# A change to a kernel

A Trainium2 kernel in Tile for eight cores. Each change is traced through the code before it is run; then its result is given, and at the end why.

## The inputs

From the reference program:

~~~python
kernel_name = 'mk_seq_postln_d1_jaxref_r4_3b8f8a'
~~~

The reference program's inputs, by name, type and shape, before any split over the cores:

~~~text
L0_attn_hidden_states: bfloat16 [8, 512, 512]
L0_attn_in_proj_w: bfloat16 [2048, 512]
L0_attn_conv_w: bfloat16 [1024, 4]
L0_attn_conv_b: bfloat16 [1024]
L0_attn_x_proj_w: bfloat16 [64, 1024]
L0_attn_dt_proj_w: bfloat16 [1024, 32]
L0_attn_dt_proj_b: bfloat16 [1024]
L0_attn_A_log: bfloat16 [1024, 16]
L0_attn_D: bfloat16 [1024]
L0_attn_out_proj_w: bfloat16 [512, 1024]
L0_ffn_gate_w: bfloat16 [8, 512]
L0_ffn_expert_w: bfloat16 [8, 512, 512]
L0_ffn_expert_b: bfloat16 [8, 512]
~~~

## The kernel

This version passes the check below.

~~~python
from concourse import mybir
import concourse.bass as bass
F32 = mybir.dt.float32
BF = mybir.dt.bfloat16
FH = mybir.dt.float16
AF = mybir.ActivationFunctionType
ALU = mybir.AluOpType
AX = ("core_a", "core_b", "hbm")
T = 128
NCH = 4
M = 8
NS = 16
NG = NCH * M * 4
NPE = 8
def input_shard_spec():
    return {
        "L0_attn_hidden_states": (AX, None, None),
        "L0_ffn_expert_w": (AX, None, None),
        "L0_attn_out_proj_w": (None, AX),
    }
def kernel(tc, ins, outs):
    nc = tc.nc
    PS = bass.MemoryType.PSUM
    g = {k.split("_", 2)[2] if k.startswith("L0_attn") or k.startswith("L0_ffn") else k: v for k, v in ins.items()}
    hid, w_in, conv_w, conv_b = g["hidden_states"], g["in_proj_w"], g["conv_w"], g["conv_b"]
    w_x, w_dt, b_dt, A_log, D_, w_o = g["x_proj_w"], g["dt_proj_w"], g["dt_proj_b"], g["A_log"], g["D"], g["out_proj_w"]
    gate_w, ew, eb = g["gate_w"], g["expert_w"], g["expert_b"]
    out = outs[0]
    groups = [list(range(8))]
    NPM = 4
    from contextlib import ExitStack
    with ExitStack() as st:
        pool = lambda name, bufs, **k: st.enter_context(tc.tile_pool(name=name, bufs=bufs, **k))
        cst = pool("cst", 1)
        stg = pool("stg", 2)
        wk = pool("wk", 2)
        wk1 = pool("wk1", 1)
        wk3 = pool("wk3", 3)
        dr = pool("dr", 2, space=bass.MemoryType.DRAM)
        pA = pool("pA", 1, space=PS)
        pB = pool("pB", 7 - 1 - NPM, space=PS)
        pY = pool("pY", 1, space=PS)
        pM = pool("pM", NPM, space=PS)
        st.enter_context(tc.manual_schedule(engines=None))
        x_sb = cst.tile([128, NCH, 512], BF, name="x_sb")
        ident = cst.tile([128, 128], BF, name="ident")
        identh = cst.tile([128, 128], FH, name="identh")
        ones = cst.tile([128, T], BF, name="ones")
        cw16 = cst.tile([128, M, 5], BF, name="cw16")
        cw = cst.tile([128, M, 5], F32, name="cw")
        smallw = wk3.tile([128, 2048], BF, name="h")
        xpn = smallw[:, 0:1024]
        dtn = smallw[:, 1024:2048].rearrange("p (m k) -> p m k", m=M)
        al = cst.tile([128, M, NS], BF, name="al")
        A32 = cst.tile([128, M, NS], F32, name="A32")
        D16 = cst.tile([128, M], BF, name="D16")
        gwn = wk3.tile([128, 512], BF, name="te")
        ebp = cst.tile([128, 512], BF, name="ebp")
        bias1 = cst.tile([128, 1], F32, name="bias1")
        g16 = cst.tile([128, 128], BF, name="g16")
        wT = cst.tile([128, 4, 2048], BF, name="wT")
        wall = cst.tile([128, 8, 5, 512], BF, name="wall")
        Dw = cst.tile([128, M, 5, 128], BF, name="Dw")
        DA = cst.tile([128, M, NPE, 128], BF, name="DA")
        DD = cst.tile([128, M, 128], BF, name="DD")
        xpT = cst.tile([128, M, 128], BF, name="xpT")
        dtT = cst.tile([128, 1024], BF, name="dtT")
        gwT = cst.tile([128, 4, 128], BF, name="gwT")
        hl = cst.tile([128, M, NS], BF, name="hl")
        NDA = 8
        dAb = [cst.tile([128, 4, T], F32, name=f"dA{i}") for i in range(NDA)]
        py4 = pY.tile([128, 4, T], F32, name="py4")
        wxs = stg.tile([128, 8, 512], BF, name="stg")
        wzs = stg.tile([128, 8, 512], BF, name="stg")
        nc.sync.dma_start(out=x_sb[:, 0, :], in_=hid[0, 0:128, :])
        def ld_wx(i):
            nc.sync.dma_start(out=wxs[:, 2 * i:2 * i + 2, :], in_=w_in[256 * i:256 * i + 256, :].rearrange("(m p) k -> p m k", p=128))
        for i in range(4):
            ld_wx(i)
        nc.scalar.dma_start(out=cw16[:, :, 0:4], in_=conv_w[:, :].rearrange("(m p) k -> p m k", p=128))
        nc.scalar.dma_start(out=cw16[:, :, 4:5], in_=conv_b[:].rearrange("(m p o) -> p m o", p=128, o=1))
        nc.scalar.dma_start(out=al[:], in_=A_log[:, :].rearrange("(m p) n -> p m n", p=128))
        nc.gpsimd.memset(ident[:], 1.0)
        nc.gpsimd.affine_select(out=ident[:], in_=ident[:], pattern=[[-1, 128]], compare_op=ALU.is_equal, fill=0.0, base=0, channel_multiplier=1)
        nc.gpsimd.memset(bias1[:], 1.0)
        nc.gpsimd.affine_select(out=bias1[:], in_=bias1[:], pattern=[[0, 1]], compare_op=ALU.is_equal, fill=0.0, base=-32, channel_multiplier=1)
        nc.vector.memset(smallw[:], 0.0)
        nc.vector.memset(ones[:], 1.0)
        nc.vector.memset(gwn[:], 0.0)
        nc.vector.memset(ebp[:], 0.0)
        nc.vector.memset(g16[:], 0.0)
        for i in range(NDA):
            nc.vector.memset(dAb[i][:, :, 0:1], 0.0)
        nc.sync.dma_start(out=xpn[0:32, :], in_=w_x[0:32, :])
        nc.sync.dma_start(out=xpn[64:80, :], in_=w_x[48:64, :])
        nc.sync.dma_start(out=xpn[96:112, :], in_=w_x[32:48, :])
        nc.sync.dma_start(out=dtn[:, :, 0:32], in_=w_dt[:, :].rearrange("(m p) k -> p m k", p=128))
        nc.sync.dma_start(out=dtn[:, :, 32:33], in_=b_dt[:].rearrange("(m p o) -> p m o", p=128, o=1))
        for i in range(2):
            nc.sync.dma_start(out=wzs[:, 4 * i:4 * i + 4, :], in_=w_in[1024 + 512 * i:1536 + 512 * i, :].rearrange("(m p) k -> p m k", p=128))
        nc.sync.dma_start(out=D16[:], in_=D_[:].rearrange("(m p) -> p m", p=128))
        nc.sync.dma_start(out=x_sb[:, 1:4, :], in_=hid[0, 128:512, :].rearrange("(c p) k -> p c k", p=128))
        nc.sync.dma_start(out=gwn[0:8, :], in_=gate_w[:, :])
        alt = [0]
        only = {"p": None}
        def pmt(dt=F32, shape=(4, 128)):
            if only["p"]:
                p, nm = only["p"]
                return p.tile([128, *shape], dt, name=nm)
            if wide[0]:
                alt[0] = (alt[0] + 1) % 7
                p, nm = [(pM, "pm"), (pB, "pb"), (pM, "pm"), (pA, "pa"), (pM, "pm"), (pB, "pb"), (pM, "pm")][alt[0]]
                return p.tile([128, *shape], dt, name=nm)
            return pM.tile([128, *shape], dt, name="pm")
        wide = [True]
        def acopy(d, s):
            nc.scalar.copy(d, s)
        def vcopy(d, s):
            nc.vector.tensor_copy(d, s)
        def transpose4(dst, srcs, ev, dt=BF):
            p = pmt(dt)
            for j, s in enumerate(srcs):
                nc.tensor.transpose(p[:, j, :], s, (ident if dt == BF else identh)[:])
            ev(dst, p[:])
        def load_exp_ln(sid=6):
            nc.scalar.add_instruction(mybir.InstLoadActFuncSet(name=nc.get_next_instruction_name(), act_func_set_id=sid, engine=mybir.EngineType.Activation))
        def prep_w(half, m, ev):
            src = wzs if half else wxs
            mm = half * 8 + m
            transpose4(wT[:, :, mm * 128:(mm + 1) * 128], [src[:, m, kt * 128:(kt + 1) * 128] for kt in range(4)], ev)
        def prep_Dw(hf):
            for m, k in [(m, k) for m in range(hf * 4, hf * 4 + 4) for k in range(4)] + [(m, 4) for m in range(hf * 4, hf * 4 + 4)]:
                if True:
                    nc.vector.tensor_scalar(out=Dw[:, m, k, :], in0=ident[:], scalar1=cw[:, m, k:k + 1], scalar2=None, op0=ALU.mult)
        def prep_Dw_p(hf):
            sl = slice(hf * 4, hf * 4 + 4)
            nc.gpsimd.tensor_tensor(out=Dw[:, sl], in0=ident[:].unsqueeze(1).unsqueeze(1).to_broadcast([128, 4, 5, 128]),
                                    in1=cw16[:, sl].unsqueeze(3).to_broadcast([128, 4, 5, 128]), op=ALU.mult)
        def prep_xpT(hf, ev):
            transpose4(xpT[:, hf * 4:hf * 4 + 4, :], [xpn[:, (hf * 4 + j) * 128:(hf * 4 + j + 1) * 128] for j in range(4)], ev)
        def prep_dtT(hf, ev):
            transpose4(dtT[:, hf * 512:(hf + 1) * 512].rearrange("p (j d) -> p j d", j=4), [dtn[:, hf * 4 + j, :] for j in range(4)], ev)
        def prep_DA_v(m):
            for i in range(NPE):
                n = i + 4 * (i // 4)
                nc.vector.tensor_scalar(out=DA[:, m, i, :], in0=ident[:], scalar1=A32[:, m, n:n + 1], scalar2=None, op0=ALU.mult)
        def prep_DA_p(m):
            for i in range(2):
                nc.gpsimd.tensor_tensor(out=DA[:, m, 4 * i:4 * i + 4, :], in0=ident[:].unsqueeze(1).to_broadcast([128, 4, 128]),
                                        in1=A32[:, m, 8 * i:8 * i + 4].unsqueeze(2).to_broadcast([128, 4, 128]), op=ALU.mult)
        def prep_DD():
            nc.gpsimd.tensor_tensor(out=DD[:], in0=ident[:].unsqueeze(1).to_broadcast([128, M, 128]),
                                    in1=D16[:].unsqueeze(2).to_broadcast([128, M, 128]), op=ALU.mult)
        own = {}
        def own_load():
            own["n"] = stg.tile([128, 8, 512], BF, name="stg")
            nc.sync.dma_start(out=own["n"][:, 0:4, :], in_=ew[0].rearrange("(a p) k -> p a k", p=128))
            nc.sync.dma_start(out=own["n"][:, 4, :].rearrange("p (a k) -> p a k", a=4), in_=w_o[:, :].rearrange("(a p) k -> p a k", p=128))
            nc.sync.dma_start(out=ebp[0:8, :], in_=eb[:, :])
            own["t"] = stg.tile([128, 8, 512], BF, name="stg")
        def own_T(i):
            n, t = own["n"], own["t"]
            if i < 4:
                srcs = [n[:, a, i * 128:(i + 1) * 128] for a in range(4)]
            else:
                srcs = [n[:, 4, a * 128:(a + 1) * 128] for a in range(4)]
            transpose4(t[:, i, :].rearrange("p (a o) -> p a o", a=4), srcs, vcopy)
        def own_send():
            with tc.collective(replica_groups=groups, shared_outs=[wall[:]], sems=1) as cc:
                (recv,) = cc.sems
                inc = cc.remote_dma_broadcast_einops(wall[:], own["t"][:, 0:5, :], remote_sem=recv, repeat="R p a f -> S p R a f")
                cc.wait_inc(recv, inc, acquire=[wall[:]])
        def prep_gate():
            transpose4(gwT[:], [gwn[:, kt * 128:(kt + 1) * 128] for kt in range(4)], acopy)
        S = [dict() for _ in range(NCH)]
        def pro_xT(c):
            s = S[c]
            s["xT"] = wk.tile([128, 4, T], BF, name="xT")
            transpose4(s["xT"][:], [x_sb[:, c, kt * 128:(kt + 1) * 128] for kt in range(4)], acopy)
            s["xin"] = wk.tile([128, M, 3 + T], FH, name="xin")
            if c == 0:
                nc.gpsimd.memset(s["xin"][:, :, 0:3], 0.0)
            else:
                nc.gpsimd.tensor_copy(s["xin"][:, :, 0:3], S[c - 1]["xin"][:, :, T:T + 3])
        def mm_w(c, p, j, m):
            for kt in range(4):
                nc.tensor.matmul(p[:, j, :], wT[:, kt, m * 128:(m + 1) * 128], S[c]["xT"][:, kt, :], start=(kt == 0), stop=(kt == 3))
        def pro_in(c, i, ev=acopy):
            s = S[c]
            hf, j = i // 4, i % 4
            if j == 0:
                s["pin"] = pmt()
            mm_w(c, s["pin"], j, i)
            if j == 3:
                ev(s["xin"][:, hf * 4:hf * 4 + 4, 3:3 + T], s["pin"][:])
        def pro_conv(c, m):
            s = S[c]
            hf, j = m // 4, m % 4
            if j == 0:
                s["pc", hf] = pmt()
            p = s["pc", hf]
            for k in range(4):
                nc.tensor.matmul(p[:, j, :], Dw[:, m, k, :], s["xin"][:, m, k:k + T], start=(k == 0), stop=False)
            nc.tensor.matmul(p[:, j, :], Dw[:, m, 4, :], ones[:], start=False, stop=True)
        def pro_z(c, i):
            s = S[c]
            hf, j = i // 4, i % 4
            if j == 0:
                s["pz", hf] = pmt()
            mm_w(c, s["pz", hf], j, 8 + i)
            if i == 0:
                s["sz"] = wk.tile([128, M, T], FH, name="sz")
            if j == 3:
                acopy(s["sz"][:, hf * 4:hf * 4 + 4, :], s["pz", hf][:])
        def silu_x(c, hf):
            s = S[c]
            if hf == 0:
                s["xc"] = wk.tile([128, M, T], FH, name="xc")
            nc.scalar.activation(s["xc"][:, hf * 4:hf * 4 + 4, :], s["pc", hf][:], AF.Silu)
        def silu_z(c):
            sz = S[c]["sz"]
            nc.scalar.activation(sz[:], sz[:], AF.Silu)
        def pro_silu(c):
            silu_x(c, 0)
            silu_x(c, 1)
            silu_z(c)
            load_exp_ln()
        def pro_xp(c):
            s = S[c]
            xc = s["xc"]
            p = pmt(F32, (512,))
            s["pxp"] = p
            for m in range(M):
                nc.tensor.matmul(p[:, 0:T], xpT[:, m, :], xc[:, m, :], start=(m == 0), stop=(m == M - 1))
        def pro_xp2(c):
            s = S[c]
            xc, p = s["xc"], s["pxp"]
            for m in range(M):
                nc.tensor.matmul(p[:, T:T + NS], xc[:, m, :], xpT[:, m, 96:112], start=(m == 0), stop=(m == M - 1))
            s["dtC"] = wk.tile([128, T], BF, name="dtC")
            s["BT"] = wk.tile([128, NS], F32, name="BT")
            if c == 0:
                nc.vector.tensor_scalar(out=s["dtC"][:], in0=p[:, 0:T], scalar1=bias1[:], scalar2=None, op0=ALU.add)
                nc.vector.tensor_copy(s["BT"][:], p[:, T:T + NS])
            else:
                nc.scalar.activation(s["dtC"][:], p[:, 0:T], AF.Identity, bias=bias1[:])
                nc.scalar.copy(s["BT"][:], p[:, T:T + NS])
            cd = dr.tile([NS, T], BF, name="cd")
            nc.sync.dma_start(out=cd[:], in_=s["dtC"][64:80, :])
            s["Cb"] = wk.tile([128, NS, T], BF, name="Cb")
            nc.sync.dma_start(out=s["Cb"][:], in_=cd[:].partition_broadcast(128))
        def pro_Bd(c, q):
            s = S[c]
            if q == 0:
                s["Bd"] = wk.tile([128, NS, T], BF, name="Bd")
            if c == 0:
                for n in range(4 * q, 4 * q + 4):
                    nc.vector.tensor_scalar(out=s["Bd"][:, n, :], in0=ident[:], scalar1=s["BT"][:, n:n + 1], scalar2=None, op0=ALU.mult)
            else:
                nc.gpsimd.tensor_tensor(out=s["Bd"][:, 4 * q:4 * q + 4, :], in0=ident[:].unsqueeze(1).to_broadcast([128, 4, 128]),
                                        in1=s["BT"][:, 4 * q:4 * q + 4].unsqueeze(2).to_broadcast([128, 4, 128]), op=ALU.mult)
        def pro_dt(c, hf):
            s = S[c]
            if hf == 0:
                s["dl"] = wk.tile([128, M, T], BF, name="dl")
            p = pmt()
            for j in range(4):
                m = hf * 4 + j
                nc.tensor.matmul(p[:, j, :], dtT[:, m * 128:(m + 1) * 128], s["dtC"][:], start=True, stop=True)
            a = wk.tile([128, 4, T], F32, name="spa")
            nc.scalar.activation(a[:], p[:], AF.Abs)
            nc.scalar.activation(a[:], a[:], AF.Exp, scale=-1.0)
            nc.scalar.activation(a[:], a[:], AF.Ln, bias=1.0)
            s["spp", hf] = (p, a)
        def pro_sp(c, hf):
            s = S[c]
            p, a = s["spp", hf]
            sl = slice(hf * 4, hf * 4 + 4)
            nc.vector.scalar_tensor_tensor(out=s["dl"][:, sl, :], in0=p[:], scalar=0.0, in1=a[:], op0=ALU.max, op1=ALU.add)
            u = wk.tile([128, 4, T], BF, name="u")
            nc.vector.tensor_tensor(out=u[:], in0=s["dl"][:, sl, :], in1=s["xc"][:, sl, :], op=ALU.mult)
            s["u", hf] = u
            if hf == 1:
                s["uready"] = True
        def pro_u(c, hf):
            s = S[c]
            if hf == 0:
                s["uT"] = wk.tile([128, 1024], BF, name="uT")
            transpose4(s["uT"][:, hf * 512:(hf + 1) * 512].rearrange("p (j d) -> p j d", j=4), [s["u", hf][:, j, :] for j in range(4)], acopy)
        def pro_da0(c):
            s = S[c]
            e = wk1.tile([128, M, NS], F32, name="e0")
            nc.gpsimd.tensor_tensor(out=e[:], in0=A32[:], in1=s["dl"][:, :, 0:1].to_broadcast([128, M, NS]), op=ALU.mult)
            s["e0"] = e
        def pro_da0b(c):
            s = S[c]
            e = s["e0"]
            s["da0"] = wk1.tile([128, M, NS], F32, name="da0")
            nc.scalar.activation(s["da0"][:], e[:], AF.Exp)
        gt = {}
        def on_pe(G):
            return G % 2 == 0
        def g_pa(G):
            c, m, q = G // 32, (G // 4) % 8, G % 4
            s = S[c]
            pa = pA.tile([128, 4, T], F32, name="pa")
            for j in range(4):
                nc.tensor.matmul(pa[:, j, :], DA[:, m, 2 * q + j, :], s["dl"][:, m, :], start=True, stop=True)
            s["pa", m, q] = pa
        def g_exp(G):
            c, m, q = G // 32, (G // 4) % 8, G % 4
            dA = dAb[G % NDA]
            if on_pe(G):
                nc.scalar.activation(dA[:, :, 1:], S[c]["pa", m, q][:, :, 1:], AF.Exp)
            else:
                for j in range(4):
                    n = 4 * q + j
                    nc.scalar.activation(dA[:, j, 1:], S[c]["dl"][:, m, 1:], AF.Exp, scale=A32[:, m, n:n + 1])
        def g_pb(G):
            c, m, q = G // 32, (G // 4) % 8, G % 4
            s = S[c]
            pb = pB.tile([128, 4, T], F32, name="pb")
            nc.tensor.matmul(pb[:].rearrange("p a t -> p (a t)"), s["uT"][:, m * 128:(m + 1) * 128],
                             s["Bd"][:, 4 * q:4 * q + 4, :].rearrange("p a t -> p (a t)"), start=True, stop=(c == 0))
            if c > 0:
                nc.tensor.matmul(pb[:, :, 0], ident[:], gt[c, m][:, 4 * q:4 * q + 4], start=False, stop=True)
            s["pb", m, q] = pb
        def g_gt(c, m):
            if 0 < c < NCH:
                gt[c, m] = wk3.tile([128, NS], BF, name="gt")
                nc.gpsimd.tensor_tensor(out=gt[c, m][:], in0=S[c]["da0"][:, m, :], in1=hl[:, m, :], op=ALU.mult)
        def g_scan(G):
            c, m, q = G // 32, (G // 4) % 8, G % 4
            s = S[c]
            if q == 0:
                s["h", m] = wk3.tile([128, NS, T], BF, name="h")
            nc.vector.tensor_tensor_scan(s["h", m][:, 4 * q:4 * q + 4, :].rearrange("p a t -> p (a t)"),
                                         dAb[G % NDA][:].rearrange("p a t -> p (a t)"), s["pb", m, q][:].rearrange("p a t -> p (a t)"),
                                         0.0, ALU.mult, ALU.add)
        def g_prod(G):
            c, m, q = G // 32, (G // 4) % 8, G % 4
            s = S[c]
            h = s["h", m]
            if G >= NG - 2:
                if G == NG - 2:
                    s["pr", m, 3] = wk3.tile([128, 8, T], BF, name="pr")
                eng, sl = (nc.gpsimd, slice(0, 4)) if G == NG - 2 else (nc.vector, slice(4, 8))
                eng.tensor_tensor(out=s["pr", m, 3][:, sl, :], in0=h[:, 4 * q:4 * q + 4, :], in1=s["Cb"][:, 4 * q:4 * q + 4, :], op=ALU.mult)
                return
            pr = wk3.tile([128, 8, T], BF, name="pr")
            k = 4 * (q - 1)
            nc.gpsimd.tensor_tensor(out=pr[:], in0=h[:, k:k + 8, :], in1=s["Cb"][:, k:k + 8, :], op=ALU.mult)
            s["pr", m, q] = pr
            if q == 3 and c + 1 < NCH:
                nc.gpsimd.tensor_copy(hl[:, m, :], h[:, :, T - 1])
        def g_py(G, half):
            c, m, q = G // 32, (G // 4) % 8, G % 4
            s = S[c]
            py = py4[:, m % 4, :]
            if q == 1 and half == 0:
                nc.tensor.matmul(py, DD[:, m, :], s["xc"][:, m, :], start=True, stop=False)
            for j in range(4 * half, 4 * half + 4):
                nc.tensor.matmul(py, ident[:], s["pr", m, q][:, j, :], start=False, stop=(q == 3 and j == 7))
        def g_gate(c, m):
            s = S[c]
            if m == 0:
                s["yg"] = wk.tile([128, M, T], BF, name="yg")
            nc.vector.tensor_tensor(out=s["yg"][:, m, :], in0=py4[:, m % 4, :], in1=s["sz"][:, m, :], op=ALU.mult)
        def ln_stats(src, eps=1e-5):
            st6 = wk1.tile([128, 6], F32, name="st6")
            mv = wk1.tile([128, 2], F32, name="mv")
            rs = wk.tile([128, 2], F32, name="rs")
            ve = wk.tile([128, 2], F32, name="ve")
            nc.vector.bn_stats(st6[:], src)
            nc.vector.bn_aggr(mv[:], st6[:])
            nc.vector.tensor_scalar(out=ve[:, 0:1], in0=mv[:, 1:2], scalar1=eps, scalar2=None, op0=ALU.add)
            nc.vector.tensor_scalar(out=ve[:, 1:2], in0=mv[:, 0:1], scalar1=-1.0, scalar2=None, op0=ALU.mult)
            return rs, ve
        def ln_apply(dst, src, rsve):
            rs, ve = rsve
            nc.scalar.activation(rs[:, 0:1], ve[:, 0:1], AF.Ln)
            nc.scalar.activation(rs[:, 0:1], rs[:, 0:1], AF.Exp, scale=-0.5)
            nc.scalar.activation(rs[:, 1:2], ve[:, 1:2], AF.Copy, scale=rs[:, 0:1])
            nc.scalar.activation(dst, src, AF.Identity, bias=rs[:, 1:2], scale=rs[:, 0:1])
        def epi_out(c, i):
            s = S[c]
            if i == 0:
                s["po"] = pmt(F32, (512,)) if c < NCH - 1 else pB.tile([128, 512], F32, name="pb")
                nc.tensor.matmul(s["po"][:], ident[:], x_sb[:, c, :], start=True, stop=False)
            for m in ((0, 1), (2, 3, 4), (5, 6, 7), (2, 3, 4, 5), (6,), (7,))[i]:
                nc.tensor.matmul(s["po"][:], s["yg"][:, m, :], wall[:, m, 4, :], start=False, stop=(m == M - 1))
        def epi_ln1(c):
            s = S[c]
            s["rs1"] = ln_stats(s["po"][:])
        def epi_ln1b(c):
            s = S[c]
            s["x1"] = wk1.tile([128, 512], FH, name="x1")
            ln_apply(s["x1"][:], s["po"][:], s["rs1"])
        def epi_x1T(c):
            s = S[c]
            s["x1T"] = wk1.tile([128, 4, T], FH, name="x1T")
            transpose4(s["x1T"][:], [s["x1"][:, kt * 128:(kt + 1) * 128] for kt in range(4)], acopy, FH)
        def epi_gate1(c):
            s = S[c]
            p = pmt(F32, (512,))
            for kt in range(4):
                nc.tensor.matmul(p[:, 0:8], s["x1T"][:, kt, :], gwT[:, kt, 0:8], start=(kt == 0), stop=(kt == 3))
            s["plg"] = p
        def epi_gate1b(c):
            s = S[c]
            p = s["plg"]
            lg = wk1.tile([128, 8], F32, name="lg")
            nc.vector.tensor_copy(lg[:], p[:, 0:8])
            t8 = wk1.tile([128, 8], F32, name="t8")
            nc.vector.max(t8[:], lg[:])
            nm = wk1.tile([128, 1], F32, name="nm")
            nc.vector.tensor_scalar(out=nm[:], in0=t8[:, 0:1], scalar1=-1.0, scalar2=None, op0=ALU.mult)
            e8 = wk1.tile([128, 8], F32, name="e8")
            s["gate"] = (lg, t8, e8, nm)
        def epi_gate1c(c):
            lg, t8, e8, nm = S[c]["gate"]
            nc.scalar.activation(e8[:], lg[:], AF.Exp, bias=nm[:])
        def epi_gate2(c):
            s = S[c]
            lg, t8, e8, nm = s["gate"]
            ge = wk.tile([128, 8], F32, name="ge")
            sm = wk1.tile([128, 1], F32, name="sm")
            nc.vector.scalar_tensor_tensor(out=ge[:], in0=lg[:], scalar=t8[:, 1:2], in1=e8[:], op0=ALU.is_ge, op1=ALU.mult, accum_out=sm[:])
            nc.vector.reciprocal(sm[:], sm[:])
            nc.vector.tensor_scalar(out=ge[:], in0=ge[:], scalar1=sm[:], scalar2=None, op0=ALU.mult)
            s["ge"] = ge
            nc.vector.tensor_copy(g16[:, 0:8], ge[:])
        def epi_gate3(c):
            s = S[c]
            pt = pmt(BF)
            nc.tensor.transpose(pt[:, 0, :], g16[:], ident[:])
            s["gT"] = wk1.tile([128, 128], BF, name="gT")
            nc.scalar.copy(s["gT"][:], pt[:, 0, :])
        def epi_moe_mm(c, e, half=None):
            s = S[c]
            if half != 1:
                s["pe", e] = pmt(F32, (512,))
            for kt in (range(4) if half is None else range(2 * half, 2 * half + 2)):
                nc.tensor.matmul(s["pe", e][:], s["x1T"][:, kt, :], wall[:, e, kt, :], start=(kt == 0), stop=(kt == 3))
        def epi_moe_ev(c, e):
            s = S[c]
            if e in DVE_E:
                if e == 1:
                    s["acc"] = wk1.tile([128, 512], FH, name="acc")
                nc.vector.scalar_tensor_tensor(out=s["acc"][:], in0=s["pe", e][:], scalar=s["ge"][:, e:e + 1],
                                               in1=(s["x1"] if e == 1 else s["acc"])[:], op0=ALU.mult, op1=ALU.add)
            else:
                te = wk3.tile([128, 512], BF, name="te")
                nc.scalar.activation(te[:], s["pe", e][:], AF.Copy, scale=s["ge"][:, e:e + 1])
                s["te", e] = te
        def epi_moe_pf(c, alone=False):
            s = S[c]
            s["pf"] = pmt(F32, (512,))
            nc.tensor.matmul(s["pf"][:], s["gT"][:], ebp[:], start=True, stop=alone)
        def epi_moe_acc(c, e):
            s = S[c]
            if e == 7:
                nc.tensor.matmul(s["pf"][:], identh[:], s["acc"][:], start=False, stop=True)
            elif e not in DVE_E:
                nc.tensor.matmul(s["pf"][:], ident[:], s["te", e][:], start=False, stop=False)
        def epi_fin(c):
            s = S[c]
            s["rs2"] = ln_stats(s["pf"][:])
        def epi_finb(c):
            s = S[c]
            rs = s["rs2"]
            s["res"] = wk1.tile([128, 512], BF, name="res")
            ln_apply(s["res"][:], s["pf"][:], rs)
        def epi_send(c):
            s = S[c]
            ev = stg.tile([128, 8, 512], BF, name="stg")
            with tc.collective(replica_groups=groups, shared_outs=[ev[:]], sems=1) as cc:
                (recv,) = cc.sems
                inc = cc.remote_dma_broadcast_einops(ev[:], s["res"][:], remote_sem=recv, repeat="R p f -> S p R f")
                cc.wait_inc(recv, inc, acquire=[ev[:]])
            s["ev"] = ev
        def epi_store(c):
            nc.sync.dma_start(out=out[:, c * 128:(c + 1) * 128, :].rearrange("r p f -> p r f"), in_=S[c]["ev"][:])
        def U(cost, gap, f, *a, act=0.0, ps=0, need=0, tag=None, after=()):
            def run():
                f(*a)
            run.nm = getattr(f, '__name__', '') + str(a)
            run.head = False
            ch = a[0] if a else 0
            run.act, run.ps, run.need, run.tag, run.after = act, ps, max(need, ps), tag and (ch, tag), [((ch, t), lag) for t, lag in after]
            return (cost, gap, run)
        def four(i, act=0.43):
            return dict(ps={0: 1, 3: -1}.get(i % 4, 0), act=act if i % 4 == 3 else 0.0)
        def pro_phase1(c):
            L = [U(264, 0, pro_xT, c, act=0.43, need=1)]
            L += [U(264, 2 if i == 0 else 0, pro_in, c, i, **four(i)) for i in range(8)]
            L += [U(330, 0, pro_conv, c, i, ps=int(i % 4 == 0)) for i in range(4)]
            L += [U(264, 0, pro_z, c, i, **four(i)) for i in range(8)]
            L += [U(330, 0, pro_conv, c, i, ps=int(i % 4 == 0)) for i in range(4, 8)]
            return L
        def pro_phase2(c):
            A = [U(528, 2, pro_xp, c, ps=1), U(528, 0, pro_xp2, c, act=0.3, ps=-1), U(264, 2, pro_dt, c, 0, act=1.4, ps=1), U(264, 0, pro_dt, c, 1, act=1.4, ps=1),
                 U(0, 3, pro_sp, c, 0, ps=-1), U(0, 0, pro_sp, c, 1, ps=-1), U(0, 0, pro_da0, c), U(0, 3, pro_da0b, c, act=0.2)]
            B = [U(0, 0, pro_Bd, c, 0), U(264, 1, pro_u, c, 0, act=0.43, need=1), U(0, 0, pro_Bd, c, 1), U(264, 0, pro_u, c, 1, act=0.43, need=1),
                 U(0, 0, pro_Bd, c, 2), U(0, 0, pro_Bd, c, 3)]
            return A, B
        def weave(A, B):
            out_ = []
            na, nb = len(A), len(B)
            ib = 0
            for ia, a in enumerate(A):
                out_.append(a)
                while ib * na < (ia + 1) * nb and ib < nb:
                    out_.append(B[ib])
                    ib += 1
            return out_ + B[ib:]
        def epi_units(c):
            def ev(e):
                return U(0, 0, epi_moe_ev, c, e, act=0.0 if e in DVE_E else 0.52, ps=-1, tag=f"ev{e}", after=((f"mm{e}", 1), ("g2", 1)))
            def mm(e):
                return [U(530, 0, epi_moe_mm, c, e, 0, ps=1, after=(("xt", 0),)), U(530, 0, epi_moe_mm, c, e, 1, tag=f"mm{e}")]
            L = [U(800, 0, epi_out, c, 0, ps=1), U(800, 0, epi_out, c, 1), U(800, 0, epi_out, c, 2, tag="o"),
                 U(0, 0, epi_ln1, c, tag="ls", after=(("o", 1),)), U(0, 0, epi_ln1b, c, act=0.95, ps=-1, tag="ln", after=(("ls", 1),)),
                 U(264, 0, epi_x1T, c, act=0.43, need=1, tag="xt", after=(("ln", 0),)),
                 U(100, 0, epi_gate1, c, ps=1, tag="g1", after=(("xt", 0),)), *mm(0),
                 U(0, 0, epi_gate1b, c, ps=-1, tag="g1b", after=(("g1", 1),)), *mm(1),
                 U(0, 0, epi_gate1c, c, act=0.2, tag="g1c", after=(("g1b", 1),)), U(0, 0, epi_gate2, c, tag="g2", after=(("g1c", 0.5),)),
                 U(60, 0, epi_gate3, c, act=0.15, need=1, tag="g3", after=(("g2", 1),)), U(264, 0, epi_moe_pf, c, ps=1, after=(("g3", 0.2),))]
            for e in range(8):
                L.append(ev(e))
                if e + 2 < 8:
                    L += mm(e + 2)
                if e > 0 and (e - 1) not in DVE_E:
                    L.append(U(264, 0, epi_moe_acc, c, e - 1, after=((f"ev{e-1}", 0),)))
            L += [U(264, 0, epi_moe_acc, c, 7, tag="acc", after=(("ev7", 1),)), U(0, 0, epi_fin, c, tag="fs", after=(("acc", 1),)), U(0, 0, epi_finb, c, act=0.95, ps=-1, tag="fin", after=(("fs", 1),)),
                  U(0, 0, epi_send, c, tag="send", after=(("fin", 1),)), U(0, 0, epi_store, c, after=(("send", 4),))]
            for i in range(7):
                L[i][2].head = True
            return L
        def pro_list(c):
            L = []
            P1 = pro_phase1(c + 1) if c + 1 < NCH else []
            if c == 0:
                pw = [U(264, 0, prep_w, 1, m, vcopy, need=1) for m in range(8)]
                L += [U(264, 0, pro_dt, 0, 1, act=1.4, ps=1), P1.pop(0)] + pw[0:3] + [U(0, 1, pro_sp, 0, 1, ps=-1), U(264, 1, pro_u, 0, 1, act=0.43, need=1)]
                L += pw[3:]
                L += [U(264, 1 if i == 0 else 0, pro_z, 0, i, **four(i)) for i in range(8)] + P1[0:8]
                P1 = P1[8:]
                L.append(U(0, "hole3", lambda: [silu_z(0), load_exp_ln(), S[0].update(zdone=True)]))
                L.append(U(0, 0, own_load))
            if c + 1 == NCH:
                return L
            A, B = pro_phase2(c + 1)
            if c > 0:
                P1 = P1[:13] + [U(0, "s8", lambda: None)] + P1[13:]
            L += P1 + [U(0, "hole4", pro_silu, c + 1, ps=-2)]
            L += A + (B if c > 0 else weave(B, [U(264, 0, own_T, i, need=1) for i in range(5)] + [U(264, 0, prep_gate, act=0.43, need=1)] + [U(0, 0, own_send)]))
            return L
        DVE_E = (1, 4, 7)
        ASC = 0.78
        DBG = True
        load_exp_ln()
        pro_xT(0)
        nc.vector.tensor_copy(cw[:, :, 0:4], cw16[:, :, 0:4])
        for m in range(4):
            prep_w(0, m, acopy if m != 3 else vcopy)
            if m == 0:
                for mm, k in [(mm, k) for mm in range(4) for k in range(4)]:
                    nc.vector.tensor_scalar(out=Dw[:, mm, k, :], in0=ident[:], scalar1=cw[:, mm, k:k + 1], scalar2=None, op0=ALU.mult)
        prep_Dw_p(1)
        for i in range(2):
            pro_in(0, i)
        for m in range(4, 6):
            prep_w(0, m, vcopy if m == 4 else acopy)
        for i in range(2, 4):
            pro_in(0, i)
        nc.vector.tensor_copy(cw[:, :, 4:5], cw16[:, :, 4:5])
        for mm in range(4):
            nc.vector.tensor_scalar(out=Dw[:, mm, 4, :], in0=ident[:], scalar1=cw[:, mm, 4:5], scalar2=None, op0=ALU.mult)
        nc.scalar.activation(A32[:], al[:], AF.Exp)
        load_exp_ln(18)
        for m in range(6, 8):
            prep_w(0, m, vcopy)
        nc.vector.tensor_scalar(out=A32[:], in0=A32[:], scalar1=-1.0, scalar2=None, op0=ALU.mult)
        for m in range(2, 4):
            prep_DA_p(m)
        prep_DD()
        for i in range(4, 6):
            pro_in(0, i)
        for i in range(2):
            pro_conv(0, i)
        for i in range(6, 8):
            pro_in(0, i, vcopy)
        for i in range(2, 4):
            pro_conv(0, i)
        silu_x(0, 0)
        prep_xpT(0, vcopy)
        prep_xpT(1, vcopy)
        for i in range(4, 8):
            pro_conv(0, i)
        silu_x(0, 1)
        load_exp_ln()
        prep_dtT(0, vcopy)
        prep_dtT(1, vcopy)
        prep_DA_v(0)
        pro_xp(0)
        pro_xp2(0)
        pro_dt(0, 0)
        for q in range(4):
            pro_Bd(0, q)
        pro_sp(0, 0)
        g_pa(0)
        pro_u(0, 0)
        prep_DA_v(1)
        for m in range(4, 8):
            prep_DA_p(m)
        nc.gpsimd.tensor_copy(identh[:], ident[:])
        wide[0] = False
        LE = NDA - 2
        CMAX = 1000.0
        BUD = [700.0, 750.0, 750.0, 800.0]
        npa = 0
        exp_done = {-1: 0.0, -2: 0.0}
        act_free = 0.0
        for n in range(2):
            g_exp(n)
            exp_done[n] = 0.0
            npa += 1
        g_pb(0)
        PYL = 4
        GDL = 2
        pq, eq, gates = [], [], []
        psum = [0]
        rel = []
        res = {}
        stt = {"p": [9, 0.0], "e": [9, 0.0]}
        done = {"p": 0.0, "e": 0.0}
        def ready(q, key, k, force):
            cost, gap, f = q[0]
            if psum[0] + f.need + sum(t > G for t in rel) > NPM:
                return False
            if gap == "s8":
                return k >= 6
            if isinstance(gap, str):
                return force or npa - G >= 5
            if force:
                return True
            if any(G < res.get(t, 1e9) + lag for t, lag in f.after):
                return False
            if stt[key][0] < min(gap, 3) or (gap and G < stt[key][1] - 0.3):
                return False
            return f.act < 0.9 or npa - G >= 4
        def emit(q, key, k):
            nonlocal act_free
            cost, gap, f = q.pop(0)
            f()
            hole = int(gap[4:]) if isinstance(gap, str) and gap[0] == "h" else 0
            if DBG:
                print('DBG', key, G // 32, k, npa - G, round(act_free - G, 2), f.nm, psum[0], round(credit, 0))
            act_free = max(act_free, G) + ASC * (hole + f.act)
            psum[0] += f.ps
            rel[:] = [t for t in rel if t > G]
            if f.act or hole:
                for _ in range(max(-f.ps, 1 if f.need > f.ps == 0 else 0)):
                    rel.append(act_free)
            done[key] += cost
            if f.tag:
                res[f.tag] = act_free if f.act else G
            stt[key][0] = 0
            if hole or f.act:
                stt[key][1] = act_free
            elif gap:
                stt[key][1] = 0.0
            return cost
        credit = 0.0
        sq = []
        for G in range(NG):
            k = G % 32
            c = G // 32
            if k == 0 and G < NG:
                assert not pq, len(pq)
                pq = pro_list(c)
                stt["p"] = [9, 0.0]
                done["p"] = 0.0
            if k == 6 and 0 < c < NCH:
                eq += epi_units(c - 1)
            P = G - PYL - 2 - GDL
            if P >= 0 and P % 4 == 3:
                gates.append((P // 32, (P // 4) % 8))
            while gates and (gates[0][0] > 0 or S[0].get("zdone")):
                g_gate(*gates.pop(0))
            if G + 1 < NG:
                g_pb(G + 1)
            emitted = 0
            while npa < NG and npa <= G + LE and emitted < 2 and (npa < 32 or "uready" in S[npa // 32]):
                if on_pe(npa):
                    if exp_done.get(npa - 2, 0.0) > G + 0.5 and npa > G + 1:
                        break
                    g_pa(npa)
                g_exp(npa)
                act_free = max(act_free, G) + ASC * (0.45 if on_pe(npa) else 1.1)
                exp_done[npa] = act_free
                npa += 1
                emitted += 1
            if G < NG:
                g_scan(G)
                if G % 4 == 3 and G + 5 < NG and G >= 27:
                    g_gt((G + 5) // 32, ((G + 5) // 4) % 8)
                if G % 2 == 1 or G == NG - 2:
                    g_prod(G)
            for half in range(2):
                P = G - PYL - half
                if P >= 0 and P % 2 == 1 and P < NG:
                    g_py(P, half)
            for key in stt:
                stt[key][0] += 1
            credit = min(credit + BUD[c] + (100.0 if k < 16 and 0 < c < 3 else 0.0), CMAX)
            force = k >= 26
            while eq and eq[0][2].nm.startswith(("epi_send", "epi_store")):
                sq.append(eq.pop(0))
            if sq and ready(sq, "e", k, False):
                emit(sq, "e", k)
            while pq or eq:
                first = "e" if eq and eq[0][2].head and ready(eq, "e", k, False) or not pq else "p"
                pick = None
                for key in (first, "e" if first == "p" else "p"):
                    q = pq if key == "p" else eq
                    if key == "e" and q and q[0][2].need and not ready(q, key, k, False):
                        for i in range(1, min(4, len(q))):
                            if q[i][2].nm.startswith("epi_moe_ev") and ready(q[i:], key, k, False):
                                q.insert(0, q.pop(i))
                                break
                    fo = force and key == "p"
                    if q and ready(q, key, k, fo) and (fo or q[0][0] == 0 or credit >= q[0][0] / 2):
                        pick = key
                        break
                if pick is None:
                    break
                credit -= emit(pq if pick == "p" else eq, pick, k)
            if k == 31:
                print("DBG", c, len(eq), credit)
        c = NCH - 1
        s = S[c]
        g_py(NG - 5, 1)
        g_py(NG - 3, 0)
        g_py(NG - 3, 1)
        g_gate(c, 6)
        rest = sq + eq
        while any(u[2].nm.startswith(("epi_moe_pf", "epi_gate", "epi_x1T", "epi_ln1")) for u in rest):
            rest.pop(0)[2]()
        def run(kind, n=99, e=None):
            i = 0
            while i < len(rest) and n > 0:
                if rest[i][2].nm.startswith(kind):
                    rest.pop(i)[2]()
                    n -= 1
                else:
                    i += 1
        epi_out(c, 0)
        epi_out(c, 3)
        g_py(NG - 1, 0)
        epi_out(c, 4)
        g_py(NG - 1, 1)
        g_gate(c, 7)
        epi_out(c, 5)
        epi_ln1(c)
        have = sum(u[2].nm.startswith("epi_moe_ev") for u in rest) - (sum(u[2].nm.startswith("epi_moe_mm") for u in rest) + 1) // 2
        first = 2 * (3 - have) - sum(u[2].nm.startswith("epi_moe_mm") for u in rest) % 2
        run("epi_moe_mm", first)
        epi_ln1b(c)
        while any(u[2].nm.startswith("epi_moe_mm") for u in rest):
            run("epi_moe_ev", 1)
            run("epi_moe_mm", 2)
        only["p"] = pA, "pa"
        epi_x1T(c)
        epi_gate1(c)
        only["p"] = pB, "pb"
        epi_moe_mm(c, 0)
        epi_gate1b(c)
        epi_gate1c(c)
        epi_moe_mm(c, 1)
        epi_gate2(c)
        only["p"] = None
        run("epi_moe_ev")
        run("epi_moe_acc")
        only["p"] = pA, "pa"
        epi_gate3(c)
        x7 = wk3.tile([128, 512], BF, name="te")
        nc.vector.tensor_scalar(out=x7[:], in0=s["x1"][:], scalar1=s["ge"][:, 7:8], scalar2=None, op0=ALU.mult)
        epi_moe_ev(c, 0)
        epi_moe_ev(c, 1)
        run("epi_fin", 1)
        only["p"] = None
        epi_moe_mm(c, 2)
        epi_moe_pf(c)
        epi_moe_mm(c, 3)
        run("epi_finb")
        x7T = wk3.tile([128, 8, T], BF, name="pr")
        only["p"] = pA, "pa"
        transpose4(x7T[:, 0:4, :], [x7[:, kt * 128:(kt + 1) * 128] for kt in range(4)], acopy)
        only["p"] = None
        for e in range(2, 7):
            if e + 2 < 7:
                epi_moe_mm(c, e + 2)
            epi_moe_ev(c, e)
            if e > 2:
                epi_moe_acc(c, e - 1)
            else:
                epi_moe_acc(c, 0)
                run("epi_send")
        nc.tensor.matmul(s["pf"][:], identh[:], s["acc"][:], start=False, stop=False)
        epi_moe_acc(c, 6)
        for kt in range(4):
            nc.tensor.matmul(s["pf"][:], x7T[:, kt, :], wall[:, 7, kt, :], start=False, stop=(kt == 3))
        run("epi_store")
        epi_fin(c)
        epi_finb(c)
        epi_send(c)
        epi_store(c)
        assert not rest, [u[2].nm for u in rest]
~~~

## The check

Each version is built for the chip and then run in the instruction-level simulator with its race detector on. The run must end, and the outputs must be finite and agree with the reference within bounds. A version can fail by a data race, a semaphore race, a deadlock, NaN or inf, wrong values, a read of memory that it has not written, or a refusal by the build. The simulator fills memory that was never written with NaN and refuses most reads of bytes that still belong to an earlier tile. Tile gives a tile its slot at its first write; tiles of one tag take their slots in the order in which the code first writes them, while other ready work may be reordered; a deadlock over slots is found when the kernel is built.

## Change 1, to the kernel above

~~~diff
--- before.py
+++ after.py
@@ -385,9 +385,9 @@
         def epi_out(c, i):
             s = S[c]
             if i == 0:
-                s["po"] = pmt(F32, (512,)) if c < NCH - 1 else pB.tile([128, 512], F32, name="pb")
+                s["po"] = pmt(F32, (512,)) if c < NCH - 1 else pA.tile([128, 512], F32, name="pa")
                 nc.tensor.matmul(s["po"][:], ident[:], x_sb[:, c, :], start=True, stop=False)
-            for m in ((0, 1), (2, 3, 4), (5, 6, 7), (2, 3, 4, 5), (6,), (7,))[i]:
+            for m in ((0, 1), (2, 3, 4), (5, 6, 7), (5,), (6,), (7,))[i]:
                 nc.tensor.matmul(s["po"][:], s["yg"][:, m, :], wall[:, m, 4, :], start=False, stop=(m == M - 1))
         def epi_ln1(c):
             s = S[c]
@@ -444,11 +444,11 @@
                 nc.tensor.matmul(s["pe", e][:], s["x1T"][:, kt, :], wall[:, e, kt, :], start=(kt == 0), stop=(kt == 3))
         def epi_moe_ev(c, e):
             s = S[c]
-            if e in DVE_E:
-                if e == 1:
+            if e in DVE_E[c]:
+                if e == DVE_E[c][0]:
                     s["acc"] = wk1.tile([128, 512], FH, name="acc")
                 nc.vector.scalar_tensor_tensor(out=s["acc"][:], in0=s["pe", e][:], scalar=s["ge"][:, e:e + 1],
-                                               in1=(s["x1"] if e == 1 else s["acc"])[:], op0=ALU.mult, op1=ALU.add)
+                                               in1=(s["x1"] if e == DVE_E[c][0] else s["acc"])[:], op0=ALU.mult, op1=ALU.add)
             else:
                 te = wk3.tile([128, 512], BF, name="te")
                 nc.scalar.activation(te[:], s["pe", e][:], AF.Copy, scale=s["ge"][:, e:e + 1])
@@ -461,7 +461,7 @@
             s = S[c]
             if e == 7:
                 nc.tensor.matmul(s["pf"][:], identh[:], s["acc"][:], start=False, stop=True)
-            elif e not in DVE_E:
+            elif e not in DVE_E[c]:
                 nc.tensor.matmul(s["pf"][:], ident[:], s["te", e][:], start=False, stop=False)
         def epi_fin(c):
             s = S[c]
@@ -516,7 +516,7 @@
             return out_ + B[ib:]
         def epi_units(c):
             def ev(e):
-                return U(0, 0, epi_moe_ev, c, e, act=0.0 if e in DVE_E else 0.52, ps=-1, tag=f"ev{e}", after=((f"mm{e}", 1), ("g2", 1)))
+                return U(0, 0, epi_moe_ev, c, e, act=0.0 if e in DVE_E[c] else 0.52, ps=-1, tag=f"ev{e}", after=((f"mm{e}", 1), ("g2", 1)))
             def mm(e):
                 return [U(530, 0, epi_moe_mm, c, e, 0, ps=1, after=(("xt", 0),)), U(530, 0, epi_moe_mm, c, e, 1, tag=f"mm{e}")]
             L = [U(800, 0, epi_out, c, 0, ps=1), U(800, 0, epi_out, c, 1), U(800, 0, epi_out, c, 2, tag="o"),
@@ -530,7 +530,7 @@
                 L.append(ev(e))
                 if e + 2 < 8:
                     L += mm(e + 2)
-                if e > 0 and (e - 1) not in DVE_E:
+                if e > 0 and (e - 1) not in DVE_E[c]:
                     L.append(U(264, 0, epi_moe_acc, c, e - 1, after=((f"ev{e-1}", 0),)))
             L += [U(264, 0, epi_moe_acc, c, 7, tag="acc", after=(("ev7", 1),)), U(0, 0, epi_fin, c, tag="fs", after=(("acc", 1),)), U(0, 0, epi_finb, c, act=0.95, ps=-1, tag="fin", after=(("fs", 1),)),
                   U(0, 0, epi_send, c, tag="send", after=(("fin", 1),)), U(0, 0, epi_store, c, after=(("send", 4),))]
@@ -546,7 +546,7 @@
                 L += pw[3:]
                 L += [U(264, 1 if i == 0 else 0, pro_z, 0, i, **four(i)) for i in range(8)] + P1[0:8]
                 P1 = P1[8:]
-                L.append(U(0, "hole3", lambda: [silu_z(0), load_exp_ln(), S[0].update(zdone=True)]))
+                L.append(U(0, "hole3", lambda: [silu_z(0), load_exp_ln(), S[0].update(zdone=G)]))
                 L.append(U(0, 0, own_load))
             if c + 1 == NCH:
                 return L
@@ -556,7 +556,7 @@
             L += P1 + [U(0, "hole4", pro_silu, c + 1, ps=-2)]
             L += A + (B if c > 0 else weave(B, [U(264, 0, own_T, i, need=1) for i in range(5)] + [U(264, 0, prep_gate, act=0.43, need=1)] + [U(0, 0, own_send)]))
             return L
-        DVE_E = (1, 4, 7)
+        DVE_E = {0: (1, 4, 7), 1: (1, 7), 2: (7,), 3: (1, 4, 7)}
         ASC = 0.78
         DBG = True
         load_exp_ln()
@@ -618,7 +618,7 @@
         wide[0] = False
         LE = NDA - 2
         CMAX = 1000.0
-        BUD = [700.0, 750.0, 750.0, 800.0]
+        BUD = [850.0, 750.0, 750.0, 800.0]
         npa = 0
         exp_done = {-1: 0.0, -2: 0.0}
         act_free = 0.0
@@ -687,7 +687,7 @@
             P = G - PYL - 2 - GDL
             if P >= 0 and P % 4 == 3:
                 gates.append((P // 32, (P // 4) % 8))
-            while gates and (gates[0][0] > 0 or S[0].get("zdone")):
+            while gates and (gates[0][0] > 0 or G >= S[0].get("zdone", 99) + 3):
                 g_gate(*gates.pop(0))
             if G + 1 < NG:
                 g_pb(G + 1)
@@ -714,6 +714,8 @@
                     g_py(P, half)
             for key in stt:
                 stt[key][0] += 1
+            if G in (NG - 6, NG - 3):
+                epi_out(c, int(G == NG - 3))
             credit = min(credit + BUD[c] + (100.0 if k < 16 and 0 < c < 3 else 0.0), CMAX)
             force = k >= 26
             while eq and eq[0][2].nm.startswith(("epi_send", "epi_store")):
@@ -756,11 +758,10 @@
                     n -= 1
                 else:
                     i += 1
-        epi_out(c, 0)
         epi_out(c, 3)
         g_py(NG - 1, 0)
+        g_py(NG - 1, 1)
         epi_out(c, 4)
-        g_py(NG - 1, 1)
         g_gate(c, 7)
         epi_out(c, 5)
         epi_ln1(c)
~~~

### Trace

1. The diff, hunk by hunk.
- `epi_out`: chunk 3's `po` moves from pB tag `pb` (2 slots) to pA tag `pa` (1 slot). Index 3 shrinks from m 2..5 to m 5.
- `epi_moe_ev`, `epi_moe_acc`, `epi_units`: `DVE_E` becomes per chunk. Chunk 1 has (1,7) and chunk 2 has (7,). This touches tags `te` (3 slots), `acc` (1) and `x1` (1).
- `zdone` holds G, and gates wait for zdone+3. This touches `py4` and `sz`.
- `BUD[0]` goes from 700 to 850.
- `epi_out(3,0)` runs at G=122 and `epi_out(3,1)` at G=125, inside the loop.
- Tail: `epi_out(c,0)` is removed, and `g_py(NG-1,1)` moves ahead of `epi_out(c,4)`.

2. Does `po` cover every m exactly once, and is each `yg` written first? Index 0 takes 0,1; index 1 takes 2,3,4; indices 3,4,5 take 5,6,7. `start=True` comes once, on the x_sb matmul, and the stop is at m=7. Gates are queued when G-8 = 96+4m+3, so at G=107+4m: m=0 at 107, m=1 at 111, m=4 at 123, m=5 at 127. G=122 needs m≤1 and G=125 needs m≤4, so both are served. m=6 is gated explicitly after the loop and m=7 before index 5. Coverage is complete.

3. Can a `g_pa` be written after `po` takes the only `pa` slot? That would deadlock: `po` ends at `epi_ln1b(3)`, which needs all the scans. The last even group is 126, and the emission bound is `npa <= G + LE` with LE=6, so 126 can go at G=120. ACT load from groups is 0.78·(0.45+1.1)/2, about 0.6 per G, and the chunk 2 units add 0.41 now and then, so the lead holds. Within G=122 the `g_pa` loop also precedes the new call. Step 6 tracks npa to 128 by G=121. After that `pmt` uses pM, because `wide[0]` is False. The tail's `only["p"] = pA, "pa"` comes after `epi_ln1b(c)`, so the slot is released by then.

4. Can the later gate read `py4` after it is overwritten? Gate (0,0) reads column block 0. Block m=4 restarts at P=17, half 0, which is G=21. Gates precede `g_py` within an iteration, so zdone+3 ≤ 21 is required. Running chunk 0's list at 850 per G:
- G=0: dt(0,1), xT(1), one prep_w; credit 58.
- G=1: two prep_w. `pro_sp` then waits on stt 2.64-0.3 and goes at G=3.
- G=4: `pro_u` and three prep_w. G=5: the last two.
- `pro_z` waits until G=7: z0..z3. G=8: z4..z6. G=9: z7.
- `pro_in(1,0)` has gap 2: G=11 in0..3, G=12 in4..6, G=13 in7.
- hole3 needs npa-G≥5. npa is 20 at G=13, a lead of 7, so zdone=13.
Gates drain at G=16. Gate (0,0) was queued at 11 and (0,1) at 15. The margin to 21 is five. The lambda's `G` is the enclosing kernel's loop variable, and `S[0].get("zdone", 99)` has a numeric default. This closes.

5. What does per-chunk `DVE_E` do to tile lifetimes? In chunk 2 the only DVE expert is 7, so `in1=(s["x1"] if e == DVE_E[c][0] else s["acc"])` reads chunk 2's `x1` at `epi_moe_ev(2,7)`. Before, the last such read was at expert 1. `x1` has one slot. `epi_ln1b(3)` writes the next `x1` in the tail. If ev(2,7) were still in `rest` then, it would run at `run("epi_moe_ev")`, behind `epi_gate1b(3)` on the Vector queue. That needs chunk 3's `x1`, which waits for the slot ev(2,7) frees: a deadlock. The question is therefore whether ev(2,7) is emitted by G=127.

6. Chunk 2's epilogue by hand, with 800 credit per G. Chunk 3 has no `pq`, since `pro_list(3)` returns [], and the start is G=102 if `eq` is empty:
- 102, 103, 104: epi_out. 105: ln1. 106: ln1b, ACT to about 107.1.
- 108: x1T. 109: gate1, mm0. 110: gate1b and half of mm1. 111: rest of mm1, gate1c. 113: gate2. 114: gate3, ev0, ev1. 115: pf, half of mm2.
- 116: rest of mm2, half of mm3. 117: rest of mm3, acc0, ev2. 118: half of mm4. 119: acc1, ev3. 120: half of mm5. 121: acc2, ev4; group 127 is emitted, npa 128.
- 122: mm6. 123: acc3, ev5, half of mm7. 124: rest of mm7, acc4, ev6. 125: acc5, ev7, acc6.
So ev7 goes at 125, and acc7 at 126. Two iterations of slack remain.

7. Does chunk 1's epilogue leave a backlog at G=102? From k=6 of chunk 2, its units cost about 13.4k: 2400 out, 8480 mm, 1848 acc and small ones. The prologue of chunk 3 still owes about 5.5k, for 18.9k in all. Credit is 10·850+16·750 = 20.5k in chunk 2 and about 4.8k more before k=6 of chunk 3. The credit cap and ACT lags lose some, but 6 kG of headroom exists; correction: about 6.4k of credit. Send and store leave through `sq`. A backlog over two iterations would meet step 5's deadlock. The exact count is not run here, so this stays the main risk.

8. Do `te` slots suffice for chunk 2? An ev may be pulled over one acc(e-1), giving at most three live, equal to the 3 slots. In step 6 at most two or three are live, and none is outstanding at the tail once acc6 has gone. Values: `acc` = x1 + ge·pe7 in fp16; the other experts enter `pf` through `te` and `ident`. The sum is the same and bf16 rounding is slight.

9. Is moving `g_py(NG-1,1)` safe? It completes m=7's `py4` block sooner and still precedes `g_gate(c,7)`. The PSUM page says a second `first_mm` in a bank clears other groups' bits; `po` is in its own bank, so its longer life harms nothing.

10. Weighing: gates, coverage and the pA slot close by count. The riskiest new access is the late `x1` read in ev(2,7), closed by the schedule that emits it at about G=125, before `epi_ln1b(c)`. The forecast is a pass, with a slot deadlock as the alternative if chunk 1's backlog is larger.

Verdict before the run: it passes the check (chance of passing: 69 in 100).

### Result

The version deadlocked.

~~~text
concourse.bass_interp.DeadlockException: Deadlock detected!
Tile pm_3542 (needed by I-3543, InstMatmult from kernel.py::444) is waiting for a slot of tag 'pm' (without tag= or offset=, a tile's tag is its name) of pool 'pM' (bufs=4); all of that tag's slots are held by pm_3477, pm_3479, pm_3491, pm_3530.
Tile x1_3535 (needed by I-3539, InstActivation from kernel.py::384) is waiting for a slot of tag 'x1' (without tag= or offset=, a tile's tag is its name) of pool 'wk1' (bufs=1); all of that tag's slots are held by x1_3324.
If the tiles on a line above must be live at the same time, raise bufs= for their tag or give some of them another tag.
Core 0, ins I-3541, InstActivation from kernel.py::454 deadlocked waiting for instruction I-3539, InstActivation from kernel.py::384 to start in instruction I-3541
Core 0, ins I-3544, InstMatmult from kernel.py::444 deadlocked waiting for instruction I-3543, InstMatmult from kernel.py::444 to start in instruction I-3544
Core 0, ins I-3545, InstMatmult from kernel.py::444 deadlocked waiting for instruction I-3544, InstMatmult from kernel.py::444 to start in instruction I-3545
Core 0, ins I-3548, InstActivation from kernel.py::454 deadlocked waiting for instruction I-3541, InstActivation from kernel.py::454 to start in instruction I-3548
Core 0, ins I-3552, InstMatmult from kernel.py::444 deadlocked waiting for instruction I-3551, InstMatmult from /opt
~~~

## Trying a fix

Step 5 found this fault, through step 7's backlog: `x1_3535` is chunk 3's, `x1_3324` chunk 2's, awaiting ev(2,7). I-3539 is the `ln_apply` Identity; evictions I-3541 and I-3548 queue behind it, so `pm_3542` starves. A repair can emit leftover `epi_moe` units, including accumulates for `te`, before `epi_ln1b(c)`.

~~~diff
--- before.py
+++ after.py
@@ -766,11 +766,6 @@
         epi_out(c, 5)
         epi_ln1(c)
-        have = sum(u[2].nm.startswith("epi_moe_ev") for u in rest) - (sum(u[2].nm.startswith("epi_moe_mm") for u in rest) + 1) // 2
-        first = 2 * (3 - have) - sum(u[2].nm.startswith("epi_moe_mm") for u in rest) % 2
-        run("epi_moe_mm", first)
+        run("epi_moe")
         epi_ln1b(c)
-        while any(u[2].nm.startswith("epi_moe_mm") for u in rest):
-            run("epi_moe_ev", 1)
-            run("epi_moe_mm", 2)
         only["p"] = pA, "pa"
         epi_x1T(c)
~~~

`run("epi_moe")` keeps list order: each eviction precedes the matmul that needs its `pm` slot, and each accumulate frees `te` before the ring of three runs out. The old tail delayed every accumulate, which would have hidden a second deadlock on `te`. `x1`, `x1T` and `acc` of chunk 2 are finished before chunk 3 asks for them; only `pf` stays in pM. Remaining risk: a fault elsewhere in the change, such as values or a `py4` gate. Chance of passing: 88 in 100.

The patched version passed the check.

The run confirms that finishing every leftover `epi_moe` unit before `epi_ln1b(c)` cures the deadlock; the patched version was not run on a chip. It keeps all of change 1 but issues chunk 3's `epi_ln1b(c)` behind all of chunk 2's leftover `epi_moe` units. The forecast's second deadlock on `te` was never shown by a run. A second `x1` slot was not tested here.

## Why change 1 failed

The deciding rule, from the section on the check, is that a new tile takes its slot at its first write; if no slot of its tag is free, that write must therefore wait for the last use of a tile that holds one. Under this kernel's `tc.manual_schedule(engines=None)`, everything written behind that write on its engine waits too. The reported cycle closes because ev(2,7) needs the matmuls of expert 7, which stand on the Tensor queue behind the one that waits for `pm_3542`. Before the change, `DVE_E = (1, 4, 7)` put the last Vector read of `x1` at expert 1, so a tail that drained later experts after `epi_ln1b(c)` did no harm.

On a chip. The build stops while the instructions are being ordered, so no program exists and nothing reaches a chip.

The trace in hindsight. Step 5 found the `x1` dependency and the deadlock it leads to. Steps 6 and 10 dismissed it on a schedule that starts from an empty `eq` at G=102; step 7 left that premise open as the main risk.

Step 6 also leaves out two half-units. After "half of mm4" comes "acc1, ev3", and after "half of mm5" comes "acc2, ev4", while the list order is `ev(e)`, both halves of `mm(e + 2)`, then the accumulate. The missing halves of 530 fit into G=119 and G=121 beside the accumulates there (264 + 530 = 794 of 800 credit), so this omission alone need not move ev7; the false premise is the start.

Step 7 compared only credit and admitted "The exact count is not run here". Lags, `need` against `NPM` and the ACT conditions also bind. Step 6's own run, with no prologue to share, already took 102 to 126, against the 32 iterations from G=70 to G=102 in which chunk 1's epilogue shares with chunk 3's prologue.

Step 8's claim that no `te` is outstanding at the tail rests on the same schedule and fails with it: the tail itself still issued `te` evictions of chunk 2.

The tail's `run("epi_moe_mm", first)` and its `while` loop showed that leftovers were expected there, with the loop placed after `epi_ln1b(c)`.

To carry over. When a change makes a later unit the last reader of a one-slot tile, check every place that writes the next tile of that tag, including a tail that drains leftover units after that write. A schedule estimate with two iterations of slack does not close this. Either replay the list with its lags and slot limits, or issue the leftover units before that write.
